# A change to a kernel

A Trainium2 kernel in raw Bass. Each change is traced through the code before it is run; then its result is given, and at the end why.

## The inputs

From the reference program:

~~~python
kernel_name = 'mk_lm_tower_d2_tok_ids512_r4_a0b03f'
~~~

The reference program's inputs, by name, type and shape:

~~~text
x: int32 [4, 512]
itok_BS_0_4999: int32 [4, 512]
fside_BS_numeric_value: float32 [4, 512]
mask_BS_i1_0: int32 [4, 512]
L0_tok_event_table: float32 [5000, 128]
L0_tok_value_table: float32 [1250, 128]
L0_tok_w1: float32 [1, 64]
L0_tok_b1: float32 [64]
L0_tok_w2: float32 [64, 128]
L0_tok_b2: float32 [128]
L0_attn_Wq: float32 [128, 128]
L0_attn_bq: float32 [128]
L0_attn_Wk: float32 [128, 128]
L0_attn_bk: float32 [128]
L0_attn_Wv: float32 [128, 128]
L0_attn_bv: float32 [128]
L0_attn_Wo: float32 [128, 128]
L0_attn_bo: float32 [128]
L0_ffn_Wq: float32 [128, 1024]
L0_ffn_bq: float32 [1024]
L0_ffn_keys: float32 [8, 2, 64, 64]
L0_ffn_w_down: float32 [4096, 128]
L0_ffn_w_up: float32 [4096, 128]
L1_attn_w_q: float32 [128, 512]
L1_attn_w_k: float32 [128, 512]
L1_attn_w_v: float32 [128, 512]
L1_attn_w_out: float32 [512, 128]
L1_attn_b_out: float32 [128]
L1_ffn_gate_weight: float32 [128, 16]
L1_ffn_w1: float32 [16, 128, 128]
L1_ffn_b1: float32 [16, 128]
L1_ffn_w2: float32 [16, 128, 128]
L1_ffn_b2: float32 [16, 128]
~~~

## The kernel

This version passes the check below. Parts that the changes do not touch are left out, as marked.

~~~python
import concourse.bass as bass
from concourse import mybir
from contextlib import ExitStack
def tower(nc, x_idx, val_idx, num_rows, mask_idx, event_table, value_table, tok_w1, tok_b1, tok_w2b2,
          a0_wqkv, a0_bqkv, a0_wo, a0_bo, pk_wqT, pk_bq, pk_keys, pk_down, pk_up,
          a1_wq, a1_wk, a1_wv, a1_wo, a1_bo, moe_gate, moe_w1, moe_b1, moe_w2, moe_b2, out):
    F32, BF16, F32R = mybir.dt.float32, mybir.dt.bfloat16, mybir.dt.float32r
    I32, U32 = mybir.dt.int32, mybir.dt.uint32
    ALU, ACT, AX = mybir.AluOpType, mybir.ActivationFunctionType, mybir.AxisListType
    ds = bass.ds
    P = 128
    B, S, D = 4, 512, 128
    TPB = S // P
    NT = B * TPB
    EPS = 1e-5
    HD = tok_w1.shape[0]
    H = 8
    UNITS = H * TPB
    DH0 = D // H
    AUG = 32
    HPG = P // AUG
    DH1 = 64
    NK, TOP = 64, 8
    HK = H * TOP
    NU, NV = 128, 32
    HALF = P // 2
    GT = 16
    GP = HALF // GT
    IG = 4
    NE, CAP = 16, S // 16 * 2
    EP = 32
    with ExitStack() as ctx:
        def sb(name, shape, dt=F32):
            return ctx.enter_context(nc.sbuf_tensor(name, shape, dt))
        def sem(name):
            return ctx.enter_context(nc.semaphore(name))
        bank = [ctx.enter_context(nc.psum_tensor(f"bank{i}", [P, 512], F32))[:, :] for i in range(2)]
        quad = ctx.enter_context(nc.psum_tensor("quad", [P, 4, 512], F32))
        bank += [quad[:, i, :] for i in range(4)]
        bank += [ctx.enter_context(nc.psum_tensor(f"bank{i}", [P, 512], F32))[:, :] for i in (6, 7)]
# ... lines 41 to 45 left out
        def h_tile(t):
            return h[:, ds(t * D, D)]
# ... lines 48 to 63 left out
        class Scope:
            def __init__(self):
                self.stack = ExitStack()
            def sb(self, name, shape, dt=F32):
                return self.stack.enter_context(nc.sbuf_tensor(name, shape, dt))
            def close(self):
                self.stack.close()
# ... lines 71 to 110 left out
        sC = Scope()
# ... lines 112 to 114 left out
        one_u_t = sC.sb("one_u", [P, NU, HALF], BF16)
        iota_u_t = sC.sb("iota_u", [P, NU, HALF], BF16)
        one_u, iota_u = one_u_t[:], iota_u_t[:]
        one_v = sC.sb("one_v", [P, NV, HALF], BF16)
        w_v = sC.sb("w_v", [P, 3, NV, HALF], BF16)
        iota8 = sC.sb("iota8", [P, 1, TOP])
        wqT_s = vals_t[:, 0:1024].rearrange("p (h d) -> p h d", h=H)
        keys_s = vals_t[:, 1024:2048].rearrange("p (h n) -> p h n", h=H)
        bqb_s = vals_t[:, 2048:3072].rearrange("p (h t) -> p h t", h=H)
        keyw = sC.sb("keyw", [P, H * P])
        keyb = sC.sb("keyb", [P, H * P])
        sc = sC.sb("sc", [P, H, 2, NK])
        m8 = sC.sb("m8", [P, H, 2, TOP])
        i8 = sC.sb("i8", [P, H, 2, TOP], U32)
        pair_s = sC.sb("pair_s", [P, H, TOP, TOP])
        b8 = sC.sb("b8", [P, H, TOP])
        bi = sC.sb("bi", [P, H, TOP], U32)
        bab = sC.sb("bab", [P, 2, HK], U32)
        ext = sC.sb("ext", [P, 2, HK, TOP])
        ij = sC.sb("ij", [P, 2, HK])
        jhi = sC.sb("jhi", [P, HK])
        uvp = sC.sb("uvp", [P, 3, 2, HK])
        pe_ = sC.sb("pe_", [P, H, TOP])
        pz = sC.sb("pz", [P, 2, H])
        uT = sC.sb("uT", [P, HALF], BF16)
        vT = sC.sb("vT", [P, HALF], BF16)
        pT = sC.sb("pT", [P, HALF])
        pres = sC.sb("pres", [P, 2, HALF])
        psp = sC.sb("psp", [P, 3, HALF], BF16)
# ... lines 144 to 176 left out
            def __init__(self, n):
                self.var = sem(n + "_var_ready")
                self.rstd = sem(n + "_rstd_ready")
                self.xn = sem(n + "_xn_ready")
                self.ps = sem(n + "_xnT_in_psum")
                self.sb = sem(n + "_xnT_in_sbuf")
        lnB, lnC, lnD, lnE = LN("lnB"), LN("lnC"), LN("lnD"), LN("lnE")
# ... lines 184 to 200 left out
        qkv_ps, qkv_sb = sem("qkv_in_psum"), sem("qkv_in_sbuf")
        sig2, sigma, nf, enf, aug = sem("q_var"), sem("q_sigma"), sem("q_nf"), sem("q_exp_nf"), sem("aug_ready")
        st_hi, st_lo, v0_hi, v0_lo = sem("stack_hi"), sem("stack_lo"), sem("v0_hi"), sem("v0_lo")
        augT_ps, augT_act, augT_dve = sem("augT_in_psum"), sem("augT_by_act"), sem("augT_by_dve")
        p1_ps, p1_hi, p1_lo = sem("proj1_in_psum"), sem("proj1_hi"), sem("proj1_lo")
        bq_b, kw_ps, kw_sb = sem("bq_spread"), sem("keyw_in_psum"), sem("keyw_in_sbuf")
        sc_ps, sc_sb, best, pexp, uvp_rdy = sem("scores_in_psum"), sem("scores_in_sbuf"), sem("best_ready"), sem("pexp"), sem("uvp_ready")
        uvpT_ps, uvpT_sb, onehot = sem("uvpT_in_psum"), sem("uvpT_in_sbuf"), sem("onehot_ready")
        g_ps, vals_rdy, in_ps, relu_rdy = sem("g_in_psum"), sem("vals_ready"), sem("inner_in_psum"), sem("relu_ready")
        ffn_ps, ffn_add = sem("ffn_in_psum"), sem("ffn_added")
        lg_ps, lg_sb, lg_exp_in, lg_exp, aff_rdy = sem("gate_in_psum"), sem("gate_max"), sem("gate_exp_in"), sem("gate_exp"), sem("aff_ready")
        affT_ps, affT_sb, gT_rdy, gN_ps, gN_rdy = sem("affT_in_psum"), sem("affT_in_sbuf"), sem("gT_ready"), sem("gN_in_psum"), sem("gN_ready")
        hid_ps, hid_sb, y_ps, y_add, b2_ps = sem("hid_in_psum"), sem("hid_ready"), sem("y_in_psum"), sem("y_added"), sem("b2_in_psum")
        seq_done = sem("sequence_done")
        block = ctx.enter_context(nc.Block())
        @block.sync
        def _(sp):
            sp.dma_start(idx_e[:], x_idx).then_inc(ld_idx, 16)
            sp.dma_start(idx_v[:], val_idx).then_inc(ld_idx, 16)
            sp.dma_start(mask_i[:], mask_idx).then_inc(ld_tok, 16)
            sp.dma_start(num_b[:], num_rows.partition_broadcast(HD)).then_inc(ld_tok, 16)
            sp.dma_start(w1c[:], tok_w1).then_inc(ld_tok, 16)
            sp.dma_start(b1c[:], tok_b1).then_inc(ld_tok, 16)
            sp.dma_start(w2b2[:], tok_w2b2).then_inc(ld_tok, 16)
            sp.dma_start(bo0[:], a0_bo).then_inc(ld_a0, 16)
            sp.dma_start(bo1[:], a1_bo).then_inc(ld_a1, 16)
            sp.dma_start(gate_w[:], moe_gate).then_inc(ld_moe, 16)
            sp.dma_start(b1e[:], moe_b1).then_inc(ld_moe, 16)
            sp.dma_start(bq_s[:], pk_bq).then_inc(ld_pk, 16)
            sp.wait_ge(h_ready, 1)
            sp.dma_start(wqkv0[:], a0_wqkv).then_inc(ld_a0, 16)
            sp.dma_start(bqkv0[:], a0_bqkv).then_inc(ld_a0, 16)
            sp.dma_start(wo0[:], a0_wo.rearrange("p (g d) -> p g d", g=H // HPG)).then_inc(ld_a0, 16)
            sp.dma_start(wd_t[:], pk_down).then_inc(ld_exp, 16)
            sp.dma_start(wu_t[:], pk_up).then_inc(ld_exp, 16)
            sp.wait_ge(a0.add, B)
            sp.dma_start(vals_t[:, 0:1024], pk_wqT).then_inc(ld_pk, 16)
            sp.dma_start(vals_t[:, 1024:2048], pk_keys).then_inc(ld_pk, 16)
            sp.wait_ge(ffn_add, NT)
            sp.dma_start(wq1, a1_wq).then_inc(ld_a1, 16)
            sp.dma_start(wk1, a1_wk).then_inc(ld_a1, 16)
            sp.dma_start(wv1, a1_wv).then_inc(ld_a1, 16)
            sp.dma_start(wo1[:], a1_wo.rearrange("p (h d) -> p h d", h=H)).then_inc(ld_a1, 16)
            sp.wait_ge(a1.add, B)
            sp.dma_start(b2e[:], moe_b2).then_inc(ld_moe, 16)
            sp.dma_start(w1_t[:], moe_w1).then_inc(ld_moe, 16)
            sp.dma_start(w2_t[:], moe_w2).then_inc(ld_moe, 16)
            for b in range(B):
                sp.wait_ge(seq_done, b + 1)
                sp.dma_start(out[b].rearrange("(j p) d -> p j d", p=P),
                             h[:, b * S:(b + 1) * S].rearrange("p (j d) -> p j d", j=TPB)).then_inc(out_dma, 16)
            sp.wait_ge(out_dma, 16 * B)
        @block.gpsimd
        def _(pool):
            pool.wait_ge(ld_idx, 32)
            for t in range(NT):
                for rows, idx, table in ((ev_rows, idx_e, event_table), (vv_rows, idx_v, value_table)):
                    nc.gpsimd.indirect_dma_start(
                        out=rows[:, t * D:(t + 1) * D], out_offset=None, in_=table,
                        in_offset=bass.IndirectOffsetOnAxis(ap=idx[:, t:t + 1].bitcast(U32), axis=0)).then_inc(gath, 16)
            nc.gpsimd.memset(ident[:], 0.0)
            nc.gpsimd.memset(ones[:], 1.0)
            nc.gpsimd.memset(mhalf[:], -0.5)
            nc.gpsimd.memset(phalf[:], 0.5)
            pool.drain()
            nc.gpsimd.affine_select(out=ident[:], in_=ident[:], compare_op=ALU.not_equal, fill=1.0, base=0,
                                    pattern=[[-1, P]], channel_multiplier=1).then_inc(consts, 1)
            def rstd_step(ln, i, n):
                pool.wait_ge(ln.var, i + 1)
                nc.gpsimd.tensor_tensor(rstd[:, 0:n], veps[:, 0:n], mhalf[:, 0:n], ALU.pow).then_inc(ln.rstd, 1)
            def normalise(a, b):
                m = a.mem
                for s in range(UNITS):
                    pool.wait_ge(a.rc, b * UNITS + s + 1)
                    if s >= 3:
                        pool.wait_ge(a.tr, b * UNITS + s - 2)
                    nc.gpsimd.tensor_tensor(m.en[:, s % 3, :], m.e[:, s % 3, :],
                                            m.rrec[:, s % 4:s % 4 + 1].to_broadcast([P, S]),
                                            ALU.mult).then_inc(a.nr, 1)
            with pool.Fori(0, B) as b:
                rstd_step(lnB, b, TPB)
                pool.wait_ge(sig2, b + 1)
                nc.gpsimd.tensor_tensor(st0[:, 2], st0[:, 1], phalf[:].rearrange("p (j h) -> p j h", j=TPB),
                                        ALU.pow).then_inc(sigma, 1)
                normalise(a0, b)
            pool.wait_ge(a0.add, B)
            nc.gpsimd.iota(iota_u, [[1, NU], [0, HALF]], base=0, channel_multiplier=0,
                           allow_small_or_imprecise_dtypes=True).then_inc(consts, 1)
            nc.gpsimd.iota(iota8[:], [[0, 1], [1, TOP]], base=0, channel_multiplier=0,
                           allow_small_or_imprecise_dtypes=True).then_inc(consts, 1)
            with pool.Fori(0, NT) as t:
                rstd_step(lnC, t, 1)
            with pool.Fori(0, B) as b:
                rstd_step(lnD, b, TPB)
                normalise(a1, b)
            with pool.Fori(0, B) as b:
                rstd_step(lnE, b, TPB)
        @block.scalar
        def _(act):
            def copy_xnT(ln, i, n=S, src=None, dst=None):
                act.wait_ge(ln.ps, i + 1)
                nc.scalar.copy(xnT[:, 0:n] if dst is None else dst,
                               bank[7][:, 0:n]).then_inc(ln.sb, 1)
            def attention(a, b):
                m = a.mem
                def exp(s):
                    act.wait_ge(a.mx, b * UNITS + s + 1)
                    if s >= 3:
                        act.wait_ge(a.nr, b * UNITS + s - 2)
                    nc.scalar.activation(m.e[:, s % 3, :], bank[s % 2][:, :], ACT.Exp,
                                         bias=m.negmax[:, s % 4:s % 4 + 1],
                                         accum_out=m.rowsum[:, s % 4:s % 4 + 1]).then_inc(a.ex, 1)
                def expT_hi(s):
                    hd, j = s // TPB, s % TPB
                    act.wait_ge(a.tr, b * UNITS + s + 1)
                    if j == 0 and hd >= 2:
                        act.wait_ge(a.pv, b * UNITS + TPB * (hd - 1))
                    nc.scalar.copy(m.eT[:, hd % 2, 0, :, j * P:(j + 1) * P],
                                   bank[2 + s % 2].rearrange("p (c n) -> p c n", c=TPB)).then_inc(a.hi, 1)
                def outT(g):
                    act.wait_ge(a.pv, b * UNITS + TPB * a.group * (g + 1))
                    nc.scalar.copy(a.oT[:, g, :], bank[4 + g % 2]).then_inc(a.ots, 1)
                for s in range(UNITS + 9):
                    if s < UNITS:
                        exp(s)
                    if 0 <= s - 3 < UNITS:
                        expT_hi(s - 3)
                    done = s - 8
                    if done > 0 and done % (TPB * a.group) == 0:
                        outT(done // (TPB * a.group) - 1)
# ... lines 331 to 334 left out
            with act.Fori(0, B) as b:
# ... lines 336 to 345 left out
                last.then_inc(v0_hi, 1)
                act.wait_ge(aug, b + 1)
                nc.scalar.copy(q_st[:, :, 0:2, :].bitcast(F32R), q_aug[:].unsqueeze(2).to_broadcast([P, TPB * H, 2, AUG])).then_inc(st_hi, 1)
                nc.scalar.copy(k_st[:, :, :, 0, :].bitcast(F32R), k_aug[:].unsqueeze(2).to_broadcast([P, TPB * H, 2, AUG])).then_inc(st_hi, 1)
                for n in range(0, 2 * H, 2):
                    act.wait_ge(augT_ps, b * 2 * H + n + 1)
                    dst = mB.qT[:, n, :] if n < H else mB.kT[:, 0, n - H, :]
                    nc.scalar.copy(dst, bank[n % 4][:, :]).then_inc(augT_act, 1)
                attention(a0, b)
            for n, (dst, src) in enumerate(((keyw, 0), (keyw, 1), (keyb, 2), (keyb, 3))):
                act.wait_ge(kw_ps, n + 1)
                nc.scalar.copy(dst[:, (src % 2) * 512:(src % 2) * 512 + 512], bank[src][:, :]).then_inc(kw_sb, 1)
            def relu_inner(t):
                if not (isinstance(t, int) and t == 0):
                    act.wait_ge(vals_rdy, t * GP)
                for g in range(NV // IG):
                    act.wait_ge(in_ps, t * (NV // IG) + g + 1)
                    nc.scalar.activation(relu_in[:, IG * g:IG * g + IG, :],
                                         bank[g % 2][:, :].rearrange("p (v t) -> p v t", v=IG),
                                         ACT.Relu).then_inc(relu_rdy, 1)
            def softmax_exp(t):
                act.wait_ge(best, t + 1)
                nc.scalar.activation(pe_[:], pe_[:], ACT.Exp).then_inc(pexp, 1)
            def copy_xnT_tile(t):
                if not (isinstance(t, int) and t == 0):
                    act.wait_ge(in_ps, t * (NV // IG))
                copy_xnT(lnC, t, P)
            def copy_uvpT(t):
                act.wait_ge(uvpT_ps, t + 1)
                for dst, c in ((uT, 1), (vT, 2), (pT, 3)):
                    for q in range(2):
                        last = nc.scalar.copy(dst[q * HALF:(q + 1) * HALF, :],
                                              bank[7][q * HALF:(q + 1) * HALF,
                                                      c * P + q * HALF:c * P + (q + 1) * HALF])
                last.then_inc(uvpT_sb, 1)
            copy_xnT_tile(0)
            relu_inner(0)
            softmax_exp(0)
            with act.Fori(0, NT - 1) as t:
                copy_uvpT(t)
                copy_xnT_tile(t + 1)
                relu_inner(t + 1)
                softmax_exp(t + 1)
            copy_uvpT(NT - 1)
            with act.Fori(0, B) as b:
                copy_xnT(lnD, b)
                for n in range(2 * H + TPB):
                    act.wait_ge(p1_ps, b * (2 * H + TPB) + n + 1)
                    src = bank[n % 4][:, :]
                    if n < H:
                        nc.scalar.mul(mD.qT[:, n, :], src, a1.scale).then_inc(p1_hi, 1)
                    elif n < 2 * H:
                        nc.scalar.copy(mD.kT[:, 0, n - H, :], src).then_inc(p1_hi, 1)
                    else:
                        nc.scalar.copy(mD.v[:, n - 2 * H, :, 0:DH1],
                                       src.rearrange("p (h d) -> p h d", h=H)).then_inc(p1_hi, 1)
                attention(a1, b)
            for b in range(B):
                act.wait_ge(lnE.ps, b + 1)
                nc.scalar.copy(xnT[:], bank[7][:, :])
                nc.scalar.copy(xnT_all[:, b * S:(b + 1) * S], bank[7][:, :]).then_inc(lnE.sb, 1)
            act.wait_ge(lg_exp_in, 1)
            nc.scalar.activation(logit, logit, ACT.Exp).then_inc(lg_exp, 1)
            act.wait_ge(affT_ps, 1)
            nc.scalar.copy(affT, bank[0][:, :]).then_inc(affT_sb, 1)
            act.wait_ge(gN_ps, 1)
            nc.scalar.copy(gN, bank[1][:, :]).then_inc(gN_rdy, 1)
            with act.Fori(0, B) as b:
                for e in range(NE):
                    act.wait_ge(hid_ps, b * NE + e + 1)
                    if e >= 2:
                        act.wait_ge(y_ps, b * NE + e - 1)
                    nc.scalar.activation(hidT[:, e % 2, :], bank[e % 2][:, :], ACT.Gelu_apprx_tanh,
                                         bias=b1e[:, e:e + 1]).then_inc(hid_sb, 1)
        @block.vector
        def _(dve):
            V = nc.vector
            def layer_norm(ln, i, first, n):
                for j in range(n):
                    V.bn_stats(stats[:, j, :], h_tile(first + j))
                dve.drain()
                for j in range(n):
                    V.bn_aggr(mv[:, j, :], stats[:, j, :])
                dve.drain()
                V.tensor_scalar(veps[:, 0:n], mv[:, 0:n, 1], EPS, None, ALU.add).then_inc(ln.var, 1)
                if ln is lnE and i:
                    dve.wait_ge(ln.ps, i)
                dve.wait_ge(ln.rstd, i + 1)
                for j in range(n):
                    last = V.tensor_scalar(xn[:, j, :], h_tile(first + j), mv[:, j, 0:1], rstd[:, j:j + 1],
                                           ALU.subtract, ALU.mult)
                last.then_inc(ln.xn, 1)
            def attention(a, b):
                m = a.mem
                def rowmax(s):
                    dve.wait_ge(a.qk, b * UNITS + s + 1)
                    V.tensor_reduce(m.negmax[:, s % 4:s % 4 + 1], bank[s % 2][:, :], AX.X, ALU.max,
                                    negate=True).then_inc(a.mx, 1)
                def invert(s):
                    dve.wait_ge(a.ex, b * UNITS + s + 1)
                    if s >= 4:
                        dve.wait_ge(a.nr, b * UNITS + s - 3)
                    V.reciprocal(m.rrec[:, s % 4:s % 4 + 1], m.rowsum[:, s % 4:s % 4 + 1]).then_inc(a.rc, 1)
                def expT_lo(s):
                    hd, j = s // TPB, s % TPB
                    dve.wait_ge(a.hi, b * UNITS + s + 1)
                    part = m.eT[:, hd % 2, :, :, j * P:(j + 1) * P]
                    V.tensor_tensor(part[:, 1], bank[2 + s % 2].rearrange("p (c n) -> p c n", c=TPB),
                                    part[:, 0].bitcast(F32), ALU.subtract).then_inc(a.lo, 1)
                for s in range(UNITS + 4):
                    if s < UNITS:
                        rowmax(s)
                    if 0 <= s - 1 < UNITS:
                        invert(s - 1)
                    if 0 <= s - 4 < UNITS:
                        expT_lo(s - 4)
                dve.wait_ge(a.proj, b + 1)
                V.tensor_tensor(h[:, ds(b * S, S)], h[:, ds(b * S, S)], bank[6], ALU.add).then_inc(a.add, 1)
            V.memset(tanhT[HD:HD + 1, :], 1.0).then_inc(tanh_done, 1)
            dve.wait_ge(ld_tok, 80)
            V.tensor_copy(mask_f[:], mask_i[:])
            dve.drain()
            dve.wait_ge(gath, 16 * 2 * NT)
            for b in range(B):
                span = slice(b * S, (b + 1) * S)
# ... lines 471 to 484 left out
            with dve.Fori(0, B) as b:
# ... lines 486 to 488 left out
                def wide(s):
                    return st0[:, s].unsqueeze(3).to_broadcast([P, TPB, H, DH0])
# ... lines 491 to 514 left out
                dve.drain()
                V.tensor_tensor(st0[:, 5], st0[:, 3], st0[:, 4], ALU.mult).then_inc(nf, 1)
                dve.wait_ge(enf, b + 1)
                V.tensor_scalar(st0[:, 7], st0[:, 6], 1.0, None, ALU.add)
# ... lines 519 to 536 left out
                V.tensor_tensor(q_st[:, :, 2:4, :].bitcast(F32R), q_aug[:].unsqueeze(2).to_broadcast([P, TPB * H, 2, AUG]),
                                q_st[:, :, 0:2, :], ALU.subtract).then_inc(st_lo, 1)
                dve.wait_ge(st_hi, 2 * b + 2)
                V.tensor_tensor(k_st[:, :, :, 1, :].bitcast(F32R), k_aug[:].unsqueeze(2).to_broadcast([P, TPB * H, 2, AUG]),
                                k_st[:, :, :, 0, :], ALU.subtract).then_inc(st_lo, 1)
                for n in range(1, 2 * H, 2):
                    dve.wait_ge(augT_ps, b * 2 * H + n + 1)
                    dst = mB.qT[:, n, :] if n < H else mB.kT[:, 0, n - H, :]
                    V.tensor_copy(dst, bank[n % 4][:, :]).then_inc(augT_dve, 1)
                attention(a0, b)
                dve.drain()
            dve.wait_ge(ld_pk, 48)
            V.tensor_copy(bqb_s, bq_s[:].unsqueeze(2).to_broadcast([P, H, P])).then_inc(bq_b, 1)
            def scores_to_sbuf(t):
                for q in range(2):
                    dve.wait_ge(sc_ps, t * 2 + q + 1)
                    V.tensor_tensor(sc[:, 4 * q:4 * q + 4].rearrange("p h a n -> p (h a n)"), bank[q][:, :],
                                    keyb[:, q * 512:(q + 1) * 512], ALU.add).then_inc(sc_sb, 1)
                dve.drain()
            def half_max():
                for n in range(2 * H):
                    V.max(m8[:, n // 2, n % 2, :], sc[:, n // 2, n % 2, :])
                dve.drain()
            def half_index():
                for n in range(2 * H):
                    V.max_index(i8[:, n // 2, n % 2, :], m8[:, n // 2, n % 2, :], sc[:, n // 2, n % 2, :])
                V.tensor_tensor(pair_s[:], m8[:, :, 0, :].unsqueeze(3).to_broadcast([P, H, TOP, TOP]),
                                m8[:, :, 1, :].unsqueeze(2).to_broadcast([P, H, TOP, TOP]), ALU.add)
                dve.drain()
            def pair_best():
                for n in range(H):
                    V.max(b8[:, n, :], pair_s[:, n].rearrange("p a b -> p (a b)"))
                dve.drain()
                V.tensor_tensor(pe_[:], b8[:], b8[:, :, 0:1].to_broadcast([P, H, TOP]),
                                ALU.subtract).then_inc(best, 1)
                for n in range(H):
                    V.max_index(bi[:, n, :], b8[:, n, :], pair_s[:, n].rearrange("p a b -> p (a b)"))
                dve.drain()
            def expert_numbers(t):
                flat = bi[:].rearrange("p h k -> p (h k)")
                V.tensor_scalar(bab[:, 0], flat, 3, None, ALU.logical_shift_right)
                V.tensor_scalar(bab[:, 1], flat, TOP - 1, None, ALU.bitwise_and)
                dve.drain()
                V.tensor_tensor(ext[:].rearrange("p s k a -> p (s k) a"),
                                bab[:].rearrange("p s k -> p (s k)").unsqueeze(2).to_broadcast([P, 2 * HK, TOP]),
                                iota8[:].to_broadcast([P, 2 * HK, TOP]), ALU.is_equal)
                dve.drain()
                for s in range(2):
                    V.tensor_tensor(ext[:, s].rearrange("p (h k) a -> p h k a", h=H),
                                    ext[:, s].rearrange("p (h k) a -> p h k a", h=H),
                                    i8[:, :, s, :].unsqueeze(2).to_broadcast([P, H, TOP, TOP]), ALU.mult)
                dve.drain()
                V.tensor_reduce(ij[:], ext[:], AX.X, ALU.add)
                dve.drain()
                V.tensor_scalar(jhi[:], ij[:, 1], float(NV), None, ALU.is_ge)
                dve.wait_ge(pexp, t + 1)
                V.tensor_reduce(pz[:, 0], pe_[:], AX.X, ALU.add)
                dve.drain()
                V.reciprocal(pz[:, 1], pz[:, 0])
                for q in range(2):
                    V.scalar_tensor_tensor(uvp[:, 0, q], ij[:, 0], 2.0, jhi[:], ALU.mult, ALU.add)
                    V.scalar_tensor_tensor(uvp[:, 1, q], jhi[:], -float(NV), ij[:, 1], ALU.mult, ALU.add)
                dve.drain()
                for q in range(2):
                    last = V.tensor_tensor(uvp[:, 2, q].rearrange("p (h k) -> p h k", h=H), pe_[:],
                                           pz[:, 1].unsqueeze(2).to_broadcast([P, H, TOP]), ALU.mult)
                last.then_inc(uvp_rdy, 1)
            def one_hots(t):
                dve.wait_ge(uvpT_sb, t + 1)
                V.tensor_copy(psp[:, 0], pT[:])
                V.tensor_tensor(one_u, iota_u, uT[:].unsqueeze(1).to_broadcast([P, NU, HALF]), ALU.is_equal)
                dve.drain()
                V.tensor_tensor(pres[:, 0], pT[:], psp[:, 0], ALU.subtract)
                V.tensor_tensor(one_v[:], iota_u[:, 0:NV, :], vT[:].unsqueeze(1).to_broadcast([P, NV, HALF]),
                                ALU.is_equal)
                dve.drain()
                V.tensor_copy(psp[:, 1], pres[:, 0])
                dve.drain()
                V.tensor_tensor(psp[:, 2], pres[:, 0], psp[:, 1], ALU.subtract)
                dve.drain()
                for s in range(3):
                    last = V.tensor_tensor(w_v[:, s], one_v[:], psp[:, s].unsqueeze(1).to_broadcast([P, NV, HALF]),
                                           ALU.mult)
                last.then_inc(onehot, 1)
            def weigh(t, c):
                dve.wait_ge(g_ps, t * GP + c + 1)
                if c == 0:
                    dve.wait_ge(relu_rdy, (t + 1) * (NV // IG))
                for q in range(2):
                    span = slice(q * HALF + c * GT, q * HALF + (c + 1) * GT)
                    last = V.tensor_tensor(vals[:, :, span], relu_in[:, :, span],
                                           quad[:, 2 * (c % 2) + q, :].rearrange("p (t v) -> p v t", v=NV), ALU.mult)
                last.then_inc(vals_rdy, 1)
            def ffn_residual(t):
                dve.wait_ge(ffn_ps, t + 1)
                V.tensor_tensor(h_tile(t), h_tile(t), bank[6][:, 0:D], ALU.add).then_inc(ffn_add, 1)
            dve.wait_ge(kw_sb, 4)
            dve.wait_ge(consts, 3)
            layer_norm(lnC, 0, 0, 1)
            scores_to_sbuf(0)
            half_max()
            half_index()
            pair_best()
            expert_numbers(0)
            with dve.Fori(0, NT - 1) as t:
                layer_norm(lnC, t + 1, t + 1, 1)
                one_hots(t)
                scores_to_sbuf(t + 1)
                weigh(t, 0)
                half_max()
                weigh(t, 1)
                half_index()
                weigh(t, 2)
                pair_best()
                weigh(t, 3)
                expert_numbers(t + 1)
                ffn_residual(t)
            one_hots(NT - 1)
            for c in range(GP):
                weigh(NT - 1, c)
            ffn_residual(NT - 1)
            dve.drain()
            with dve.Fori(0, B) as b:
                layer_norm(lnD, b, b * TPB, TPB)
                for n in range(2 * H + TPB):
                    dve.wait_ge(p1_hi, b * (2 * H + TPB) + n + 1)
                    src = bank[n % 4][:, :]
                    if n < H:
                        half = mD.qT[DH1:P, n, :]
                        V.scalar_tensor_tensor(half, src[DH1:P, :], a1.scale, half.bitcast(F32),
                                               ALU.mult, ALU.subtract).then_inc(p1_lo, 1)
                    elif n < 2 * H:
                        V.tensor_tensor(mD.kT[:, 1, n - H, :], src, mD.kT[:, 0, n - H, :].bitcast(F32),
                                        ALU.subtract).then_inc(p1_lo, 1)
                    else:
                        part = mD.v[:, n - 2 * H, :, :]
                        V.tensor_tensor(part[:, :, DH1:P], src.rearrange("p (h d) -> p h d", h=H),
                                        part[:, :, 0:DH1].bitcast(F32), ALU.subtract).then_inc(p1_lo, 1)
                attention(a1, b)
                dve.drain()
# ... lines 677 to 685 left out
            V.tensor_tensor(l3, l3, rmax[:, 0].unsqueeze(2).to_broadcast([P, NT, NE]),
                            ALU.subtract).then_inc(lg_exp_in, 1)
            dve.wait_ge(lg_exp, 1)
            V.tensor_reduce(rmax[:, 0], l3, AX.X, ALU.add)
# ... lines 690 to 721 left out
        def _(pe):
            mm, tp = nc.tensor.matmul, nc.tensor.transpose
            def transpose_xn(ln, i, n=TPB):
                pe.wait_ge(ln.xn, i + 1)
                for j in range(n):
                    last = tp(bank[7][:, j * P:(j + 1) * P], xn[:, j, :], ident[:])
                last.then_inc(ln.ps, 1)
            def attention(a, b, logits, wo, bo):
                m = a.mem
                def expT(s):
                    pe.wait_ge(a.nr, b * UNITS + s + 1)
                    if s >= 2:
                        pe.wait_ge(a.lo, b * UNITS + s - 1)
                    for c in range(TPB):
                        last = tp(bank[2 + s % 2][:, c * P:(c + 1) * P], m.en[:, s % 3, c * P:(c + 1) * P], ident[:])
                    last.then_inc(a.tr, 1)
                def pv(s):
                    hd, c = s // TPB, s % TPB
                    g = hd // a.group
                    if c == 0:
                        pe.wait_ge(a.lo, b * UNITS + TPB * (hd + 1))
                    if s % (TPB * a.group) == 0 and g >= 2:
                        pe.wait_ge(a.ots, b * a.groups + g - 1)
                    for part in range(2):
                        last = mm(bank[4 + g % 2], m.v[:, c, hd, :], m.eT[:, hd % 2, part, c, :],
                                  start=(hd % a.group == 0 and c == 0 and part == 0),
                                  stop=(hd % a.group == a.group - 1 and c == TPB - 1 and part == 1))
                    last.then_inc(a.pv, 1)
                for s in range(UNITS + 8):
                    if s < UNITS:
                        if s >= 2:
                            pe.wait_ge(a.ex, b * UNITS + s - 1)
                        logits(s)
                    if 0 <= s - 3 < UNITS:
                        expT(s - 3)
                    if s >= 8:
                        pv(s - 8)
                pe.wait_ge(a.ots, b * a.groups + a.groups)
                for j in range(TPB):
                    dst = bank[6][:, j * D:(j + 1) * D]
                    for g in range(a.groups):
                        mm(dst, a.oT[:, g, j * P:(j + 1) * P], wo(g), start=(g == 0), stop=False)
                    last = mm(dst, ones[0:1, :], bo, start=False, stop=True)
                last.then_inc(a.proj, 1)
# ... lines 766 to 774 left out
            def logits0(s):
                hd, j = s // TPB, s % TPB
                mm(bank[s % 2][:, :], mB.qT[:, hd, j * P:(j + 1) * P], mB.kT[:, 0, hd, :],
                   start=True, stop=True).then_inc(a0.qk, 1)
# ... lines 779 to 810 left out
            pe.wait_ge(ld_exp, 32)
            def scores(t):
                pe.wait_ge(lnC.sb, t + 1)
                if not (isinstance(t, int) and t == 0):
                    pe.wait_ge(relu_rdy, t * (NV // IG))
                for q in range(2):
                    mm(bank[q][:, :], xnT[:, 0:P], keyw[:, q * 512:(q + 1) * 512],
                       start=True, stop=True).then_inc(sc_ps, 1)
            def inner(t):
                for g in range(NV // IG):
                    if g < 2:
                        pe.wait_ge(sc_sb, t * 2 + g + 1)
                    else:
                        pe.wait_ge(relu_rdy, t * (NV // IG) + g - 1)
                    for q in range(IG):
                        last = mm(bank[g % 2][:, q * P:(q + 1) * P], wd[:, IG * g + q, :], xnT[:, 0:P],
                                  start=True, stop=True)
                    last.then_inc(in_ps, 1)
            def transpose_uvp(t):
                pe.wait_ge(lnC.sb, t + 1)
                pe.wait_ge(uvp_rdy, t + 1)
                for n in range(3):
                    last = tp(bank[7][:, (n + 1) * P:(n + 2) * P], uvp[:, n].rearrange("p q k -> p (q k)"), ident[:])
                last.then_inc(uvpT_ps, 1)
            def spread(t):
                pe.wait_ge(onehot, t + 1)
                for c in range(GP):
                    if c >= 2:
                        pe.wait_ge(vals_rdy, t * GP + c - 1)
                    for i in range(GT):
                        for q in range(2):
                            rows = slice(q * HALF, (q + 1) * HALF)
                            tok = c * GT + i
                            for s in range(3):
                                last = mm(quad[:, 2 * (c % 2) + q, i * NV:(i + 1) * NV], one_u[rows, :, tok],
                                          w_v[rows, s, :, tok], start=(s == 0), stop=(s == 2))
                    last.then_inc(g_ps, 1)
            def combine(t):
                pe.wait_ge(vals_rdy, (t + 1) * GP)
                for v in range(NV):
                    last = mm(bank[6][:, 0:D], vals[:, v, :], wu[:, v, :], start=(v == 0), stop=(v == NV - 1))
                last.then_inc(ffn_ps, 1)
            transpose_xn(lnC, 0, 1)
            scores(0)
            inner(0)
            with pe.Fori(0, NT - 1) as t:
                transpose_uvp(t)
                pe.wait_ge(uvpT_sb, t + 1)
                transpose_xn(lnC, t + 1, 1)
                scores(t + 1)
                spread(t)
                inner(t + 1)
                combine(t)
            transpose_uvp(NT - 1)
            spread(NT - 1)
            combine(NT - 1)
            pe.wait_ge(ld_a1, 80)
            def logits1(s):
                hd, j = s // TPB, s % TPB
                for part in range(2):
                    last = mm(bank[s % 2][:, :], mD.qT[:, hd, j * P:(j + 1) * P], mD.kT[:, part, hd, :],
                              start=(part == 0), stop=(part == 1))
                last.then_inc(a1.qk, 1)
# ... lines 874 to 913 left out
                def up(e):
                    if e >= 2:
                        pe.wait_ge(hid_sb, b * NE + e - 1)
                    mm(bank[e % 2][:, :], w1e[:, e, :], xnT_all[:, ds(b * S, S)], start=True, stop=True).then_inc(hid_ps, 1)
# ... lines 918 to 929 left out
_OUT = ((4, 512, 128), "float32")
def kernel(**inputs):
# ... lines 932 to 935 left out
    P, H, NK = 128, 8, 64
    c = np.ascontiguousarray
    def twice(w):
        return c(np.broadcast_to(w.reshape(P, 8, 1, 64), (P, 8, 2, 64))).reshape(P, 1024)
# ... lines 940 to 978 left out
    aps = {k: nc.dram_tensor("in_" + k, a.shape, mybir.dt.from_np(a.dtype), kind="ExternalInput").ap()
           for k, a in arrays.items()}
    out = nc.dram_tensor("out_0", _OUT[0], mybir.dt.float32, kind="ExternalOutput").ap()
# ... lines 982 to 985 left out
~~~

## The check

Each version is built for the chip and then run in the instruction-level simulator with its race detector on. The run must end, and the outputs must be finite and agree with the reference within bounds. A version can fail by a data race, a semaphore race, a deadlock, NaN or inf, wrong values, a read of memory that it has not written, or a refusal by the build. The simulator fills memory that was never written with NaN and refuses most reads of bytes that still belong to an earlier tile.

## Change 1, to the kernel above

~~~diff
--- before.py
+++ after.py
@@ -204,8 +204,9 @@
         augT_ps, augT_act, augT_dve = sem("augT_in_psum"), sem("augT_by_act"), sem("augT_by_dve")
         p1_ps, p1_hi, p1_lo = sem("proj1_in_psum"), sem("proj1_hi"), sem("proj1_lo")
         bq_b, kw_ps, kw_sb = sem("bq_spread"), sem("keyw_in_psum"), sem("keyw_in_sbuf")
-        sc_ps, sc_sb, best, pexp, uvp_rdy = sem("scores_in_psum"), sem("scores_in_sbuf"), sem("best_ready"), sem("pexp"), sem("uvp_ready")
+        sc_ps, sc_raw, sc_sb, best, pexp, uvp_rdy = sem("scores_in_psum"), sem("scores_copied"), sem("scores_ready"), sem("best_ready"), sem("pexp"), sem("uvp_ready")
         uvpT_ps, uvpT_sb, onehot = sem("uvpT_in_psum"), sem("uvpT_in_sbuf"), sem("onehot_ready")
+        bab_rdy, ext_rdy, psp_rdy, third_w = sem("pair_index_split"), sem("u_picked"), sem("weight_parts_ready"), sem("third_weight_part")
         g_ps, vals_rdy, in_ps, relu_rdy = sem("g_in_psum"), sem("vals_ready"), sem("inner_in_psum"), sem("relu_ready")
         ffn_ps, ffn_add = sem("ffn_in_psum"), sem("ffn_added")
         lg_ps, lg_sb, lg_exp_in, lg_exp, aff_rdy = sem("gate_in_psum"), sem("gate_max"), sem("gate_exp_in"), sem("gate_exp"), sem("aff_ready")
@@ -288,8 +289,37 @@
                            allow_small_or_imprecise_dtypes=True).then_inc(consts, 1)
             nc.gpsimd.iota(iota8[:], [[0, 1], [1, TOP]], base=0, channel_multiplier=0,
                            allow_small_or_imprecise_dtypes=True).then_inc(consts, 1)
-            with pool.Fori(0, NT) as t:
-                rstd_step(lnC, t, 1)
+            def scores_bias(t):
+                for q in range(2):
+                    pool.wait_ge(sc_raw, t * 2 + q + 1)
+                    part = sc[:, 4 * q:4 * q + 4].rearrange("p h a n -> p (h a n)")
+                    nc.gpsimd.tensor_tensor(part, part, keyb[:, q * 512:(q + 1) * 512], ALU.add).then_inc(sc_sb, 1)
+            def pick_second(t):
+                pool.wait_ge(bab_rdy, t + 1)
+                nc.gpsimd.tensor_tensor(ext[:, 1], bab[:, 1].unsqueeze(2).to_broadcast([P, HK, TOP]),
+                                        iota8[:].to_broadcast([P, HK, TOP]), ALU.is_equal)
+                pool.drain()
+                nc.gpsimd.tensor_tensor(ext[:, 1].rearrange("p (h k) a -> p h k a", h=H),
+                                        ext[:, 1].rearrange("p (h k) a -> p h k a", h=H),
+                                        i8[:, :, 1, :].unsqueeze(2).to_broadcast([P, H, TOP, TOP]),
+                                        ALU.mult).then_inc(ext_rdy, 1)
+            def third_part(t):
+                pool.wait_ge(psp_rdy, t + 1)
+                nc.gpsimd.tensor_tensor(w_v[:, 2], one_v[:], psp[:, 2].unsqueeze(1).to_broadcast([P, NV, HALF]),
+                                        ALU.mult).then_inc(third_w, 1)
+            rstd_step(lnC, 0, 1)
+            scores_bias(0)
+            rstd_step(lnC, 1, 1)
+            pick_second(0)
+            third_part(0)
+            scores_bias(1)
+            with pool.Fori(0, NT - 2) as t:
+                rstd_step(lnC, t + 2, 1)
+                pick_second(t + 1)
+                third_part(t + 1)
+                scores_bias(t + 2)
+            pick_second(NT - 1)
+            third_part(NT - 1)
             with pool.Fori(0, B) as b:
                 rstd_step(lnD, b, TPB)
                 normalise(a1, b)
@@ -378,15 +408,29 @@
                                               bank[7][q * HALF:(q + 1) * HALF,
                                                       c * P + q * HALF:c * P + (q + 1) * HALF])
                 last.then_inc(uvpT_sb, 1)
+            def copy_scores(t):
+                if not (isinstance(t, int) and t == 0):
+                    act.wait_ge(best, t)
+                for q in range(2):
+                    act.wait_ge(sc_ps, t * 2 + q + 1)
+                    nc.scalar.copy(sc[:, 4 * q:4 * q + 4].rearrange("p h a n -> p (h a n)"),
+                                   bank[q][:, :]).then_inc(sc_raw, 1)
             copy_xnT_tile(0)
+            copy_scores(0)
             relu_inner(0)
             softmax_exp(0)
-            with act.Fori(0, NT - 1) as t:
-                copy_uvpT(t)
-                copy_xnT_tile(t + 1)
+            copy_uvpT(0)
+            copy_xnT_tile(1)
+            copy_scores(1)
+            with act.Fori(0, NT - 2) as t:
+                softmax_exp(t + 1)
+                copy_uvpT(t + 1)
                 relu_inner(t + 1)
-                softmax_exp(t + 1)
+                copy_xnT_tile(t + 2)
+                copy_scores(t + 2)
+            softmax_exp(NT - 1)
             copy_uvpT(NT - 1)
+            relu_inner(NT - 1)
             with act.Fori(0, B) as b:
                 copy_xnT(lnD, b)
                 for n in range(2 * H + TPB):
@@ -420,7 +464,7 @@
         @block.vector
         def _(dve):
             V = nc.vector
-            def layer_norm(ln, i, first, n):
+            def ln_stats(ln, first, n):
                 for j in range(n):
                     V.bn_stats(stats[:, j, :], h_tile(first + j))
                 dve.drain()
@@ -428,6 +472,7 @@
                     V.bn_aggr(mv[:, j, :], stats[:, j, :])
                 dve.drain()
                 V.tensor_scalar(veps[:, 0:n], mv[:, 0:n, 1], EPS, None, ALU.add).then_inc(ln.var, 1)
+            def ln_scale(ln, i, first, n):
                 if ln is lnE and i:
                     dve.wait_ge(ln.ps, i)
                 dve.wait_ge(ln.rstd, i + 1)
@@ -435,6 +480,9 @@
                     last = V.tensor_scalar(xn[:, j, :], h_tile(first + j), mv[:, j, 0:1], rstd[:, j:j + 1],
                                            ALU.subtract, ALU.mult)
                 last.then_inc(ln.xn, 1)
+            def layer_norm(ln, i, first, n):
+                ln_stats(ln, first, n)
+                ln_scale(ln, i, first, n)
             def attention(a, b):
                 m = a.mem
                 def rowmax(s):
@@ -547,22 +595,16 @@
                 dve.drain()
             dve.wait_ge(ld_pk, 48)
             V.tensor_copy(bqb_s, bq_s[:].unsqueeze(2).to_broadcast([P, H, P])).then_inc(bq_b, 1)
-            def scores_to_sbuf(t):
-                for q in range(2):
-                    dve.wait_ge(sc_ps, t * 2 + q + 1)
-                    V.tensor_tensor(sc[:, 4 * q:4 * q + 4].rearrange("p h a n -> p (h a n)"), bank[q][:, :],
-                                    keyb[:, q * 512:(q + 1) * 512], ALU.add).then_inc(sc_sb, 1)
-                dve.drain()
             def half_max():
                 for n in range(2 * H):
                     V.max(m8[:, n // 2, n % 2, :], sc[:, n // 2, n % 2, :])
                 dve.drain()
-            def half_index():
-                for n in range(2 * H):
+            def half_index(q):
+                for n in range(q * H, q * H + H):
                     V.max_index(i8[:, n // 2, n % 2, :], m8[:, n // 2, n % 2, :], sc[:, n // 2, n % 2, :])
+            def pair_scores():
                 V.tensor_tensor(pair_s[:], m8[:, :, 0, :].unsqueeze(3).to_broadcast([P, H, TOP, TOP]),
                                 m8[:, :, 1, :].unsqueeze(2).to_broadcast([P, H, TOP, TOP]), ALU.add)
-                dve.drain()
             def pair_best():
                 for n in range(H):
                     V.max(b8[:, n, :], pair_s[:, n].rearrange("p a b -> p (a b)"))
@@ -574,50 +616,47 @@
                 dve.drain()
             def expert_numbers(t):
                 flat = bi[:].rearrange("p h k -> p (h k)")
+                V.tensor_scalar(bab[:, 1], flat, TOP - 1, None, ALU.bitwise_and).then_inc(bab_rdy, 1)
                 V.tensor_scalar(bab[:, 0], flat, 3, None, ALU.logical_shift_right)
-                V.tensor_scalar(bab[:, 1], flat, TOP - 1, None, ALU.bitwise_and)
-                dve.drain()
-                V.tensor_tensor(ext[:].rearrange("p s k a -> p (s k) a"),
-                                bab[:].rearrange("p s k -> p (s k)").unsqueeze(2).to_broadcast([P, 2 * HK, TOP]),
-                                iota8[:].to_broadcast([P, 2 * HK, TOP]), ALU.is_equal)
-                dve.drain()
-                for s in range(2):
-                    V.tensor_tensor(ext[:, s].rearrange("p (h k) a -> p h k a", h=H),
-                                    ext[:, s].rearrange("p (h k) a -> p h k a", h=H),
-                                    i8[:, :, s, :].unsqueeze(2).to_broadcast([P, H, TOP, TOP]), ALU.mult)
-                dve.drain()
-                V.tensor_reduce(ij[:], ext[:], AX.X, ALU.add)
-                dve.drain()
-                V.tensor_scalar(jhi[:], ij[:, 1], float(NV), None, ALU.is_ge)
                 dve.wait_ge(pexp, t + 1)
                 V.tensor_reduce(pz[:, 0], pe_[:], AX.X, ALU.add)
                 dve.drain()
+                V.tensor_tensor(ext[:, 0], bab[:, 0].unsqueeze(2).to_broadcast([P, HK, TOP]),
+                                iota8[:].to_broadcast([P, HK, TOP]), ALU.is_equal)
                 V.reciprocal(pz[:, 1], pz[:, 0])
+                dve.drain()
+                V.tensor_tensor(ext[:, 0].rearrange("p (h k) a -> p h k a", h=H),
+                                ext[:, 0].rearrange("p (h k) a -> p h k a", h=H),
+                                i8[:, :, 0, :].unsqueeze(2).to_broadcast([P, H, TOP, TOP]), ALU.mult)
+                for q in range(2):
+                    V.tensor_tensor(uvp[:, 2, q].rearrange("p (h k) -> p h k", h=H), pe_[:],
+                                    pz[:, 1].unsqueeze(2).to_broadcast([P, H, TOP]), ALU.mult)
+                dve.drain()
+                V.tensor_reduce(ij[:, 0], ext[:, 0], AX.X, ALU.add)
+                dve.wait_ge(ext_rdy, t + 1)
+                V.tensor_reduce(ij[:, 1], ext[:, 1], AX.X, ALU.add)
+                dve.drain()
+                V.tensor_scalar(jhi[:], ij[:, 1], float(NV), None, ALU.is_ge)
+                dve.drain()
                 for q in range(2):
                     V.scalar_tensor_tensor(uvp[:, 0, q], ij[:, 0], 2.0, jhi[:], ALU.mult, ALU.add)
-                    V.scalar_tensor_tensor(uvp[:, 1, q], jhi[:], -float(NV), ij[:, 1], ALU.mult, ALU.add)
-                dve.drain()
-                for q in range(2):
-                    last = V.tensor_tensor(uvp[:, 2, q].rearrange("p (h k) -> p h k", h=H), pe_[:],
-                                           pz[:, 1].unsqueeze(2).to_broadcast([P, H, TOP]), ALU.mult)
+                    last = V.scalar_tensor_tensor(uvp[:, 1, q], jhi[:], -float(NV), ij[:, 1], ALU.mult, ALU.add)
                 last.then_inc(uvp_rdy, 1)
             def one_hots(t):
                 dve.wait_ge(uvpT_sb, t + 1)
                 V.tensor_copy(psp[:, 0], pT[:])
-                V.tensor_tensor(one_u, iota_u, uT[:].unsqueeze(1).to_broadcast([P, NU, HALF]), ALU.is_equal)
-                dve.drain()
-                V.tensor_tensor(pres[:, 0], pT[:], psp[:, 0], ALU.subtract)
                 V.tensor_tensor(one_v[:], iota_u[:, 0:NV, :], vT[:].unsqueeze(1).to_broadcast([P, NV, HALF]),
                                 ALU.is_equal)
                 dve.drain()
+                V.tensor_tensor(pres[:, 0], pT[:], psp[:, 0], ALU.subtract)
+                V.tensor_tensor(w_v[:, 0], one_v[:], psp[:, 0].unsqueeze(1).to_broadcast([P, NV, HALF]), ALU.mult)
+                dve.drain()
                 V.tensor_copy(psp[:, 1], pres[:, 0])
                 dve.drain()
-                V.tensor_tensor(psp[:, 2], pres[:, 0], psp[:, 1], ALU.subtract)
-                dve.drain()
-                for s in range(3):
-                    last = V.tensor_tensor(w_v[:, s], one_v[:], psp[:, s].unsqueeze(1).to_broadcast([P, NV, HALF]),
-                                           ALU.mult)
-                last.then_inc(onehot, 1)
+                V.tensor_tensor(psp[:, 2], pres[:, 0], psp[:, 1], ALU.subtract).then_inc(psp_rdy, 1)
+                V.tensor_tensor(w_v[:, 1], one_v[:], psp[:, 1].unsqueeze(1).to_broadcast([P, NV, HALF]), ALU.mult)
+                V.tensor_tensor(one_u, iota_u, uT[:].unsqueeze(1).to_broadcast([P, NU, HALF]),
+                                ALU.is_equal).then_inc(onehot, 1)
             def weigh(t, c):
                 dve.wait_ge(g_ps, t * GP + c + 1)
                 if c == 0:
@@ -633,25 +672,42 @@
             dve.wait_ge(kw_sb, 4)
             dve.wait_ge(consts, 3)
             layer_norm(lnC, 0, 0, 1)
-            scores_to_sbuf(0)
+            ln_stats(lnC, 1, 1)
+            dve.wait_ge(sc_sb, 2)
+            ln_scale(lnC, 1, 1, 1)
             half_max()
-            half_index()
+            half_index(0)
+            half_index(1)
+            pair_scores()
+            dve.drain()
             pair_best()
             expert_numbers(0)
-            with dve.Fori(0, NT - 1) as t:
-                layer_norm(lnC, t + 1, t + 1, 1)
-                one_hots(t)
-                scores_to_sbuf(t + 1)
+            one_hots(0)
+            def spread_and_best(t):
+                half_max()
                 weigh(t, 0)
-                half_max()
+                half_index(0)
                 weigh(t, 1)
-                half_index()
+                half_index(1)
+                pair_scores()
                 weigh(t, 2)
+                weigh(t, 3)
+            dve.wait_ge(sc_sb, 4)
+            dve.drain()
+            with dve.Fori(0, NT - 2) as t:
+                spread_and_best(t)
+                ln_stats(lnC, t + 2, 1)
                 pair_best()
-                weigh(t, 3)
+                ln_scale(lnC, t + 2, t + 2, 1)
                 expert_numbers(t + 1)
+                one_hots(t + 1)
+                dve.wait_ge(sc_sb, 2 * (t + 3))
                 ffn_residual(t)
+            spread_and_best(NT - 2)
+            pair_best()
+            expert_numbers(NT - 1)
             one_hots(NT - 1)
+            ffn_residual(NT - 2)
             for c in range(GP):
                 weigh(NT - 1, c)
             ffn_residual(NT - 1)
@@ -819,7 +875,7 @@
             def inner(t):
                 for g in range(NV // IG):
                     if g < 2:
-                        pe.wait_ge(sc_sb, t * 2 + g + 1)
+                        pe.wait_ge(sc_raw, t * 2 + g + 1)
                     else:
                         pe.wait_ge(relu_rdy, t * (NV // IG) + g - 1)
                     for q in range(IG):
@@ -827,13 +883,15 @@
                                   start=True, stop=True)
                     last.then_inc(in_ps, 1)
             def transpose_uvp(t):
-                pe.wait_ge(lnC.sb, t + 1)
+                if not (isinstance(t, int) and t == NT - 1):
+                    pe.wait_ge(lnC.ps, t + 2)
                 pe.wait_ge(uvp_rdy, t + 1)
                 for n in range(3):
                     last = tp(bank[7][:, (n + 1) * P:(n + 2) * P], uvp[:, n].rearrange("p q k -> p (q k)"), ident[:])
                 last.then_inc(uvpT_ps, 1)
             def spread(t):
                 pe.wait_ge(onehot, t + 1)
+                pe.wait_ge(third_w, t + 1)
                 for c in range(GP):
                     if c >= 2:
                         pe.wait_ge(vals_rdy, t * GP + c - 1)
@@ -845,25 +903,37 @@
                                 last = mm(quad[:, 2 * (c % 2) + q, i * NV:(i + 1) * NV], one_u[rows, :, tok],
                                           w_v[rows, s, :, tok], start=(s == 0), stop=(s == 2))
                     last.then_inc(g_ps, 1)
-            def combine(t):
-                pe.wait_ge(vals_rdy, (t + 1) * GP)
-                for v in range(NV):
+            def combine(t, part):
+                if part == 0:
+                    pe.wait_ge(vals_rdy, (t + 1) * GP)
+                for v in range(part * NV // 2, (part + 1) * NV // 2):
                     last = mm(bank[6][:, 0:D], vals[:, v, :], wu[:, v, :], start=(v == 0), stop=(v == NV - 1))
-                last.then_inc(ffn_ps, 1)
+                if part == 1:
+                    last.then_inc(ffn_ps, 1)
             transpose_xn(lnC, 0, 1)
             scores(0)
             inner(0)
-            with pe.Fori(0, NT - 1) as t:
-                transpose_uvp(t)
-                pe.wait_ge(uvpT_sb, t + 1)
-                transpose_xn(lnC, t + 1, 1)
-                scores(t + 1)
+            transpose_xn(lnC, 1, 1)
+            transpose_uvp(0)
+            scores(1)
+            with pe.Fori(0, NT - 2) as t:
                 spread(t)
+                combine(t, 0)
+                pe.wait_ge(lnC.sb, t + 2)
+                transpose_xn(lnC, t + 2, 1)
+                transpose_uvp(t + 1)
+                combine(t, 1)
                 inner(t + 1)
-                combine(t)
+                scores(t + 2)
+            spread(NT - 2)
+            combine(NT - 2, 0)
+            pe.wait_ge(lnC.sb, NT)
             transpose_uvp(NT - 1)
+            combine(NT - 2, 1)
+            inner(NT - 1)
             spread(NT - 1)
-            combine(NT - 1)
+            combine(NT - 1, 0)
+            combine(NT - 1, 1)
             pe.wait_ge(ld_a1, 80)
             def logits1(s):
                 hd, j = s // TPB, s % TPB
~~~

### Trace

1. The hunks, in order.
 - Semaphores: adds `sc_raw`, `bab_rdy`, `ext_rdy`, `psp_rdy`, `third_w`; `sc_sb` now means "bias added".
 - GpSimd: adds `scores_bias` (`sc`, `keyb`), `pick_second` (`ext[:, 1]`, `bab[:, 1]`, `i8`) and `third_part` (`w_v[:, 2]`, `one_v`, `psp[:, 2]`), in a pipelined order.
 - ScalarE: adds `copy_scores` (banks 0 and 1 to `sc`) and reorders its loop, now NT - 2 = 14 trips.
 - VectorE: splits `layer_norm`, drops `scores_to_sbuf`, splits `half_index` from `pair_scores` and takes the drain out of it, rewrites `expert_numbers` and `one_hots`, adds `spread_and_best`, reorders the loop and epilogue.
 - TensorE: `inner` waits on `sc_raw`, `transpose_uvp` on `lnC.ps`, `spread` also on `third_w`; `combine` is halved; `transpose_xn` and `scores` run a tile further ahead.

2. Are the new GpSimd operands legal? All are in SBUF: `sc`, `keyb`, `ext`, `bab`, `iota8`, `i8`, `w_v`, `one_v`, `psp`. The PSUM read of the scores is done by ScalarE. `keyb` is written before `kw_sb` reaches 4; VectorE waits for that before `lnC.var`, which GpSimd awaits before `scores_bias(0)`. The `iota8` write is covered by `consts` 3, then `bab_rdy`.

3. Who may overwrite `sc`? `copy_scores(t)` waits `best >= t`. For tile 2, `best` = 2 comes from `pair_best` in trip 0, behind its `dve.drain()`, so every `max_index` of tile 1 that reads `sc` has finished. The in-place add waits `sc_raw` 5 and 6. VectorE waits `sc_sb >= 2 * (t + 3)` = 6 before trip 1's `half_max`. In trip 13 the value is 32, the total. Ordered.

4. Does the start deadlock? VectorE: layer norm 0, `ln_stats` of tile 1, wait `sc_sb` 2. TensorE transposes, issues `scores(0)`; ScalarE copies both halves (`sc_raw` 2); GpSimd adds (`sc_sb` 2), then does rstd 1. VectorE scales tile 1, finishes `expert_numbers(0)` with `ext_rdy` 1 and posts `uvp_rdy` 1. TensorE then runs `transpose_uvp(0)` with `lnC.ps` already 2; ScalarE copies it, then tile 1's xnT; `scores(1)` needs `lnC.sb` 2 and `relu_rdy` 8, both reachable. `copy_scores(1)` needs `best` 1, already posted. `sc_sb` 4 follows once `third_part(0)` has run, which needs `psp_rdy` 1 from `one_hots(0)`, ahead of the wait. The start runs through.

5. Does a middle trip, t = 5, close? TensorE `spread(5)` needs `onehot` 6 and `third_w` 6, from the previous trip. VectorE's four `weigh` calls bring `vals_rdy` to 24 for `combine(5, 0)`. `ln_stats` of tile 7 gives `var` 8, GpSimd answers with rstd 8. `pair_best` posts `best` 7, ScalarE `pexp` 7. `transpose_xn(7)` makes `lnC.ps` 8, exactly what `transpose_uvp(6)` waits for. ScalarE copies uvp 6, then `relu_inner(6)` needs `vals_rdy` 24 and `in_ps` 56. `scores(7)` needs `relu_rdy` 56 and `lnC.sb` 8. No cycle.

6. Can bank 7 collide? `transpose_xn(t + 2)` waits `lnC.sb >= t + 2`, and the earlier uvp copy is proved by `onehot`. ScalarE reads xn of tile t + 2 only after `copy_uvpT(t + 1)`, hence after `uvpT_ps` t + 2. TensorE does not write bank 7 while ScalarE reads it.

7. Is `xnT` kept for `inner(t + 1)`? `copy_xnT_tile(t + 2)` waits `in_ps >= (t + 2) * 8`, which is the end of that `inner`. And `xn` itself: `ln_scale(t + 2)` follows `sc_sb >= 2 * (t + 2)`, which implies the older transpose. Both hold.

8. Do the halves of `combine` disturb bank 6? v runs 0 to 15 then 16 to 31, with `start` only at 0. The transposes between them target bank 7. `combine(t + 1, 0)` needs `vals_rdy` increments that follow `ffn_residual(t)` and the drain in `half_max`.

9. GpSimd hand-offs: `third_part(t)` reads `one_v` and `psp[:, 2]`; `one_hots(t + 1)` rewrites them after `g_ps` of `spread(t)`, itself behind `third_w`. `ext[:, 1]` and `bab[:, 1]` are reused only after `ext_rdy`. `expert_numbers` has drains between `ext` compare, multiply, reduce, `jhi` and `uvp`; `one_hots` likewise.

10. The removed drain: `half_index` used to end `V.tensor_tensor(pair_s[:], ...)` then `dve.drain()`. Now `pair_scores()` has none. Who orders the write of `pair_s` before `V.max(b8[:, n, :], pair_s[:, n]...)`? The prologue has an explicit `dve.drain()` after `pair_scores()`. In the loop, `spread_and_best(t)` is followed by `ln_stats(lnC, t + 2, 1)`, which contains two drains before `pair_best()`. Those two sites close.

11. The third site is the epilogue: `spread_and_best(NT - 2)` then directly `pair_best()`. After `pair_scores()` come `weigh(14, 2)` and `weigh(14, 3)` only. `weigh` contains waits on `g_ps` 59 and 60 and no drain. Could `g_ps` 60 imply that `pair_s` has landed? `spread(14)` at c = 3 waits `vals_rdy >= 14 * 4 + 2` = 58, posted by `weigh(14, 1)`, which stands before `half_index(1)` and `pair_scores()`. The increment 59, behind `pair_scores`, is awaited by nobody before `pair_best`: `combine(14, 0)` and `relu_inner(15)` wait for 60, and neither feeds `pair_best`. The `pair_s` write also carries no increment. So the write and the eight `V.max` reads have neither semaphore nor drain between them.

12. Does queue order suffice? The Trainium skill's VectorE page says that the pipeline's own flush does not make a same-engine read-after-write safe and that a semaphore is needed; it also reports that one intervening op removed the stale read in measurement. Four `weigh` instructions intervene, so values may well be right. A detector that asks for a stated order would still find none, and the printed code drains between its other dependent VectorE pairs.

13. Weighing. Waits, counts, banks and GpSimd operands all close, and 14 trips match their epilogues. The one gap is the undrained `pair_s` write read by `pair_best()` after the loop, present on every schedule. Values are expected sound, so the forecast is a data race on `pair_s`; the doubt is whether the detector accepts the intervening instructions.

Verdict before the run: it fails with a data race (chance of passing: 21 in 100).

### Result

The version was refused by the build.

~~~text
AssertionError: tensor_tensor on nc.gpsimd: is_equal with in0 dt.uint32, in1 dt.float32 and out dt.float32 has no Pool-engine datapath: with a floating-point out the Pool engine runs only pow, or add, subtract and mult on floating-point inputs (neuron-cc: NCC_IBIR766 "the Pool engine only supports pow/add/subtract/mult for float TensorTensor", or NCC_IXCG966 / NCC_IXCG083 when in0 is a 32- or 64-bit integer); use nc.vector.tensor_tensor
  line 1052, in kernel: tower(nc, *aps.values(), out)
  line 254, in tower: @block.gpsimd
  line 313, in _: pick_second(0)
  line 299, in pick_second: nc.gpsimd.tensor_tensor(ext[:, 1], bab[:, 1].unsqueeze(2).to_broadcast([P, HK, TOP]),
~~~

## Trying a fix

The build refuses `is_equal` in `pick_second`: on GpSimd a `tensor_tensor` with a float output permits only pow, or add, subtract and mult on floating-point inputs. The change moved this compare there from VectorE. The following mult has mixed inputs: `i8` is uint32 while `ext` is float. This repair compares on VectorE and gives GpSimd a float copy of the second indices. `ij[:, 1]` can hold that copy: it is unused until its reduction, which waits for `ext_rdy`. `bab_rdy` then has to follow both the copy and the compare. The multiply stays on GpSimd. The other moved operations, float32 add and bfloat16 mult, fit the rule. Separately, the undrained epilogue `pair_s` read found in step 11 needs a drain before `pair_best()`.

~~~diff
--- before.py
+++ after.py
@@ -297,10 +297,7 @@
             def pick_second(t):
                 pool.wait_ge(bab_rdy, t + 1)
-                nc.gpsimd.tensor_tensor(ext[:, 1], bab[:, 1].unsqueeze(2).to_broadcast([P, HK, TOP]),
-                                        iota8[:].to_broadcast([P, HK, TOP]), ALU.is_equal)
-                pool.drain()
                 nc.gpsimd.tensor_tensor(ext[:, 1].rearrange("p (h k) a -> p h k a", h=H),
                                         ext[:, 1].rearrange("p (h k) a -> p h k a", h=H),
-                                        i8[:, :, 1, :].unsqueeze(2).to_broadcast([P, H, TOP, TOP]),
+                                        ij[:, 1].rearrange("p (h a) -> p h a", h=H).unsqueeze(2).to_broadcast([P, H, TOP, TOP]),
                                         ALU.mult).then_inc(ext_rdy, 1)
             def third_part(t):
@@ -617,6 +614,10 @@
             def expert_numbers(t):
                 flat = bi[:].rearrange("p h k -> p (h k)")
-                V.tensor_scalar(bab[:, 1], flat, TOP - 1, None, ALU.bitwise_and).then_inc(bab_rdy, 1)
+                V.tensor_scalar(bab[:, 1], flat, TOP - 1, None, ALU.bitwise_and)
                 V.tensor_scalar(bab[:, 0], flat, 3, None, ALU.logical_shift_right)
+                V.tensor_copy(ij[:, 1].rearrange("p (h a) -> p h a", h=H), i8[:, :, 1, :])
+                dve.drain()
+                V.tensor_tensor(ext[:, 1], bab[:, 1].unsqueeze(2).to_broadcast([P, HK, TOP]),
+                                iota8[:].to_broadcast([P, HK, TOP]), ALU.is_equal).then_inc(bab_rdy, 1)
                 dve.wait_ge(pexp, t + 1)
                 V.tensor_reduce(pz[:, 0], pe_[:], AX.X, ALU.add)
@@ -705,4 +706,5 @@
                 ffn_residual(t)
             spread_and_best(NT - 2)
+            dve.drain()
             pair_best()
             expert_numbers(NT - 1)
~~~

GpSimd now multiplies float32 by float32. The drain puts the `ij[:, 1]` copy before the compare that posts `bab_rdy`, and `ext_rdy` precedes the reduction that overwrites `ij[:, 1]`. Semaphore counts and SBUF use are unchanged. The epilogue drain orders `pair_s`. The remaining risk is an ordering fault that the build refusal hid, in a large reordering across four engines; the printed waits appear to close, so a pass is likelier. Chance of passing: 80 in 100.

The patched version passed the check.

The run confirms that the patched version builds and passes; it was not run on a chip. The patch cures the refusal and keeps the second multiply on GpSimd, but gives up the offloaded compare and adds a copy and a drain to VectorE. GpSimd's start on `pick_second` now waits for both. The float copy was a choice, not a must: with the multiply back on VectorE too, as before the change, the refusal would also be gone. The epilogue drain was never tested alone, so the run does not prove that it was needed.

## Why change 1 failed

The rule is the build's, given in its message: the Pool engine's `tensor_tensor` with a floating-point out is limited both by operation and by input dtype. Before the change the compare and the multiply with an integer input both stood on `V.tensor_tensor`, where the same build accepted them. Whether the build would accept the multiply on GpSimd is not run: the build stopped before it.

On a chip. The build refuses this version, so no program exists and nothing reaches a chip.

The trace in hindsight. Step 2 went wrong. It asked whether the new GpSimd operands were legal and closed on "All are in SBUF", which tests the memory only. It listed `bab`, `i8` and `iota8` without their dtypes and never looked at the operation.

The printed declarations show `bab` and `i8` as `U32`, with `ext` and `iota8` at the float32 default, and the call names `ALU.is_equal`. That was enough to ask whether the engine has such an operation. The exact Pool rule is printed only in the message. Step 13 then repeated that "GpSimd operands all close".

Step 8 is too broad: after the loop no `half_max`, and no other drain, stands between `ffn_residual(NT - 2)` and the `weigh` calls whose increments `combine(NT - 1, 0)` awaits. The patched version passed with this order.

The gap of steps 10 to 12 is real in the code: no drain stands between the `pair_s` write in `spread_and_best(NT - 2)` and `pair_best()`, and no semaphore wait there orders the two. The patched version has a `dve.drain()` there. Whether the race detector would have reported the gap is not run. The build comes before the race detector, so even a sure race could not be the first failure.

To carry over. When an elementwise instruction moves from VectorE to GpSimd, check its operation and the dtype of each input and of the output against what the Pool engine runs, and not only that the operands are in SBUF.
